# A change to a kernel

A Trainium2 kernel in raw Bass. Each change is traced through the code before it is run; then its result is given, and at the end why.

## The inputs

From the reference program:

~~~python
kernel_name = 'mk_vit_tower_postln_d1_tok_img256_r4_991035'
~~~

The reference program's inputs, by name, type and shape:

~~~text
x: float32 [16, 3, 128, 128]
L0_tok_conv_w: float32 [64, 3, 16, 16]
L0_tok_conv_b: float32 [64]
L0_tok_ln_w: float32 [64]
L0_tok_ln_b: float32 [64]
L0_tok_qkv_w: float32 [192, 64]
L0_tok_qkv_b: float32 [192]
L0_tok_proj_w: float32 [64, 64]
L0_tok_proj_b: float32 [64]
L0_tok_ff_w1: float32 [256, 64]
L0_tok_ff_b1: float32 [256]
L0_tok_ff_w2: float32 [64, 256]
L0_tok_ff_b2: float32 [64]
L0_attn_Wq: float32 [64, 64]
L0_attn_bq: float32 [64]
L0_attn_Wk: float32 [64, 64]
L0_attn_bk: float32 [64]
L0_attn_Wv: float32 [64, 64]
L0_attn_bv: float32 [64]
L0_attn_beta: float32 [2]
L0_ffn_ln1_w: float32 [64]
L0_ffn_ln2_w: float32 [64]
L0_ffn_wq: float32 [64, 64]
L0_ffn_wk: float32 [32, 64]
L0_ffn_wv: float32 [32, 64]
L0_ffn_wo: float32 [64, 64]
L0_ffn_router_w: float32 [8, 64]
L0_ffn_w1: float32 [8, 170, 64]
L0_ffn_w2: float32 [8, 64, 170]
L0_ffn_w3: float32 [8, 170, 64]
~~~

## The kernel

This version passes the check below. Parts that the changes do not touch are left out, as marked.

~~~python
import math
from contextlib import ExitStack
import concourse.bass as bass
from concourse import mybir
ALU = mybir.AluOpType
ACT = mybir.ActivationFunctionType
AX = mybir.AxisListType.X
F32 = mybir.dt.float32
F32R = mybir.dt.float32r
BF16 = mybir.dt.bfloat16
P = 128
B, C, IMG, PATCH = 16, 3, 128, 16
GRID = IMG // PATCH
N = GRID * GRID
D = 64
HALF = 64
COLS = B * N * D // P
HC = COLS // 2
KCH = C * PATCH * PATCH // P
W8 = B // 2
HEADS, HD = 8, 8
SLOTS = HEADS // 2
FF = 256
FH, FHD, FKV = 4, 16, 2
NE, HID = 8, 170
REST = HID - P
PER_REST = P // REST
RESTS = -(-NE // PER_REST)
CH = RESTS + NE
# ... lines 30 to 34 left out
DOWN_AT = [D * n for n in range(CH + 1)]
# ... lines 36 to 42 left out
PACK_C = dict(aq=P, ak=P, av=P, centring=P, abq=1, abk=1, abv=D, beta=2, cosines=2 * N,
              fq=P, fq_turned=P, fk=P, fk_turned=P, fv=2 * FKV * FHD, fo=P, router=NE, rope_cos=N, rope_sin=N,
# ... lines 45 to 56 left out
def build(nc, x0, x1, pack_a, pack_b, pack_c, pack_d, pack_e, out):
    with ExitStack() as ctx:
        def sb(name, shape, dt=F32):
            return ctx.enter_context(nc.sbuf_tensor(name, shape, dt))
        made = {}
        def sem(name):
            if name not in made:
                made[name] = ctx.enter_context(nc.semaphore(name))
            return made[name]
        idle_bf = sb("idle_bf", [P, 512], BF16)
        PS = ctx.enter_context(nc.psum_tensor("PS", [P, 8, 512], F32))
# ... lines 68 to 73 left out
        down_w = sb("down_w", [P, DOWN_AT[CH]])
        def a(name):
            return A[:, columns(PACK_A, name)]
        def b(name):
            return Bp[:, columns(PACK_B, name)]
        def c(name):
            return Cp[:, columns(PACK_C, name)]
# ... lines 81 to 87 left out
        means = sb("means", [P, DOWN_AT[CH] // D])
# ... lines 89 to 98 left out
        pos_b = sb("pos_b", [P, N])
        proj_bias = sb("proj_bias", [P, 1])
        h0 = sb("h0", [P, COLS])
        hidden = shared_f[:, :].rearrange("q (m s c) -> q m s c", m=2, s=2)
        f1 = sb("f1", [P, COLS])
        h2 = sb("h2", [P, COLS])
        h3 = sb("h3", [P, COLS])
# ... lines 106 to 113 left out
        attended = sb("attended", [P, COLS])
        bias = sb("bias", [P, N])
        q2_bias = sb("q2_bias", [P, 1])
# ... lines 117 to 127 left out
        h4 = sb("h4", [P, COLS])
        h4n = kf
        h4f = h0
# ... lines 131 to 135 left out
        causal_bf = sb("causal_bf", [P, 8 * N], BF16)
        ident_bf = sb("ident_bf", [P, P], BF16)
        attended3 = attended
        h5 = f1
        h45 = attended
        h5n = normed
        parts = sb("parts", [P, W8, 2, N])
        xf = sb("xf", [P, 2, 2, HC], F32R)
# ... lines 144 to 163 left out
        def const(value):
            n = CONSTS.index(value)
            return consts[:, n:n + 1]
# ... lines 167 to 172 stand in the diff
            return t[:, g * HC:(g + 1) * HC]
        def vo_part(h2, p, g):
            return vo[HALF * h2:HALF * h2 + HALF, p, 4 * g:4 * g + 4, :, h2, 0:HD]
        def vo3_part(h2, p, g):
            return vo3[HALF * h2:HALF * h2 + HALF, p, 4 * g:4 * g + 4, :, h2, 0:FHD]
# ... lines 178 to 186 left out
        REST_BANKS = (4, 7)
        HIGH_AFTER = 1
        PARTS_AT = 5
# ... lines 190 to 195 stand in the diff
        @block.sync
        def _(sp):
# ... lines 198 to 204 left out
            sp.dma_start(Cp[:, :], pack_c).then_inc(sem("pack_c_loaded"), 16)
            sp.dma_start(down_w[:, :], pack_e).then_inc(sem("down_w_loaded"), 16)
# ... lines 207 to 213 left out
        def _(pe):
            mm, tp = nc.tensor.matmul, nc.tensor.transpose
            ident = a("ident")
            def stay_awake(n, bank, cols=512):
                for _ in range(n):
                    mm(PS[:, bank, 0:cols], idle_bf[:, 0:P], idle_bf[:, 0:cols], start=True, stop=True)
            def conv_products(g, n):
                pe.wait_ge(sem(f"x_loaded{g}_{n}"), 16)
                piece = x1_sb if g else x0_sb
                for k in range(2):
                    for s in range(2):
                        m = mm(PS[HALF * s:HALF * s + HALF, 4 + g, 0:HC], x0_sb[:, n, PAIR + k * D:PAIR + (k + 1) * D],
# ... lines 226 to 232 stand in the diff
                    t = mm(PS[:, CENTRED_BANKS[g], (u % 2) * P:(u % 2 + 1) * P], emb[:, u * P:(u + 1) * P], a("centring"),
                           start=True, stop=True)
# ... lines 235 to 240 left out
            def ffn_up(name, src, u_banks, g):
                pe.wait_ge(sem(name + "_in"), g + 1)
                for m in range(2):
                    for s in range(2):
                        r = slice(HALF * s, HALF * s + HALF)
                        t = mm(PS[:, u_banks[g] + s, m * HC:(m + 1) * HC], b("ff1")[r, m * P:(m + 1) * P],
                               src[r, g * HC:(g + 1) * HC], start=True, stop=True)
                t.then_inc(sem(name + "_up"), 1)
            def ffn_down(name, g, bank):
                for m in range(2):
                    pe.wait_ge(sem(name + "_gelu"), 2 * g + m + 1)
                    for s in range(2):
                        r = slice(HALF * s, HALF * s + HALF)
                        t = mm(PS[r, bank, 0:HC], b("ff2")[:, m * D:(m + 1) * D],
                               hidden[:, m, s, g * HC:(g + 1) * HC], start=(m == 0), stop=(m == 1))
                t.then_inc(sem(name + "_down"), 1)
            def values(src, w, wide, bank, g):
                for u in (2 * g, 2 * g + 1):
                    at = (u % 2) * 2 * wide
                    t = mm(PS[:, bank, at:at + 2 * wide], src[:, u * P:(u + 1) * P], w, start=True, stop=True)
# ... lines 261 to 267 stand in the diff
                values(f1, b("wv"), D, 4 + g, g).then_inc(sem("v1_mm"), 1)
            def scores1(w):
# ... lines 270 to 280 left out
            def turn1(w):
# ... lines 282 to 284 left out
                if w >= 2:
                    pe.wait_ge(sem("att1_probs"), w - 1)
# ... lines 287 to 289 left out
            def mix1(w):
# ... lines 291 to 293 left out
                pe.wait_ge(sem("att1_probs"), w + 1)
# ... lines 295 to 303 left out
            def mixed_to_features(name, bank, g):
                pe.wait_ge(sem(name + "_divided"), g + 1)
                for k in range(2):
                    t = tp(PS[:, bank, k * P:(k + 1) * P], s2[:, (2 * g + k) * P:(2 * g + k + 1) * P], ident)
                t.then_inc(sem(name + "_back"), 1)
            def project1(g):
# ... lines 310 to 316 stand in the diff
            conv_products(0, 1)
            stay_awake(1, 3)
            conv_products(0, 2)
            stay_awake(2, 3, 256)
# ... lines 321 to 327 left out
            ffn_up("ffn1", h0, (0, 2), 0)
            centre_embedding(1)
            mm(PS[:, 2, 0:1], b("proj"), b("bv"), start=True, stop=True).then_inc(sem("proj_bv"), 1)
            ffn_down("ffn1", 0, FFN1_BANKS[0])
            stay_awake(1, 3)
# ... lines 333 to 339 stand in the diff
            ffn_down("ffn1", 1, FFN1_BANKS[1])
            scores1(1)
# ... lines 342 to 346 left out
            turn1(1)
            for w in range(3, W8):
# ... lines 349 to 382 stand in the diff
                        r = slice(HALF * s, HALF * s + HALF)
                        t = mm(PS[r, 4 * g, (w % 4) * N:(w % 4 + 1) * N], q2[r, w * N:(w + 1) * N],
                               k2[r, w * N:(w + 1) * N], start=False, stop=True, skip_group_check=True)
                t.then_inc(sem("att2_scores"), 1)
            def values2(g):
                for u in (2 * g, 2 * g + 1):
                    t = mm(PS[:, 4 * g + 2, (u % 2) * HC:(u % 2 + 1) * HC], h3[:, u * P:(u + 1) * P], values_and_centring,
                           start=True, stop=True)
                t.then_inc(sem("v2_mm"), 1)
            def mix2(g):
                pe.wait_ge(sem("v2_ready"), g + 1)
                pe.wait_ge(sem("att2_probs"), g + 1)
                for u in (2 * g, 2 * g + 1):
                    for s in range(2):
                        for p in range(2):
                            r = slice(HALF * p, HALF * p + HALF)
                            at = ((u % 2) * 2 + s) * (D + 1)
# ... lines 400 to 422 stand in the diff
            turn_h4(1)
            turned_pair(0, ("fq", "fq_turned"))
# ... lines 425 to 433 stand in the diff
                        t = mm(PS[HALF * s:HALF * s + HALF, 4 * g + hg, (w % 4) * P:(w % 4 + 1) * P],
                               q3[rows, w * N:(w + 1) * N], k3_heads[rows, w].rearrange("q h n -> q (h n)"),
                               start=False, stop=True, skip_group_check=True)
# ... lines 437 to 444 left out
            def mix3(i):
# ... lines 446 to 450 left out
                for k in range(2):
                    for s in range(2):
                        for p in range(2):
                            of, w = 2 * k + p, 4 * g + 2 * k + p
                            at = ((2 * k + s) * FKV + ch) * wide
                            t = mm(PS[HALF * p:HALF * p + HALF, 3 + 4 * g, at:at + wide],
                                   probs[:, i % 2, of * P + s * HALF:of * P + (s + 1) * HALF],
# ... lines 458 to 466 stand in the diff
                pe.wait_ge(sem("att3_ready"), g + 1)
                for u in (2 * g, 2 * g + 1):
                    t = mm(PS[:, 4 * g, (u % 2) * P:(u % 2 + 1) * P], attended3[:, u * P:(u + 1) * P], c("fo"),
                           start=False, stop=True, skip_group_check=True)
# ... lines 471 to 565 left out
            pe.wait_ge(sem("masks_made"), 3)
# ... lines 567 to 608 left out
        def _(act):
            f = nc.scalar.activation
            def bring_table(func):
                f(table_use[:, :], const(1.0), func)
# ... lines 613 to 617 left out
            def gelus(name, u_banks, g, between=None):
                act.wait_ge(sem(name + "_up"), g + 1)
                for m in range(2):
                    if m == 1 and between:
                        between()
# ... lines 623 to 635 stand in the diff
            f(std[:, 0:4], sq_sums[:, 0:4], ACT.Sqrt, scale=1.0 / D, bias=const(EPS)).then_inc(sem("ln0_std"), 1)
            bring_table(ACT.Gelu_apprx_tanh)
# ... lines 638 to 644 stand in the diff
                    t = f(q_groups[:, 4 * g:4 * g + 4, h, :], PS[:, QKV_AT[g][0][0], 0:HC].rearrange("q (w n) -> q w n", n=N), ACT.Identity,
                          scale=b("group_mask")[:, h:h + 1], bias=b("bq")[:, h:h + 1])
                t.then_inc(sem("q1_act"), 1)
            def last_slot1(g):
                act.wait_ge(sem("kf_ready"), g + 1)
                f(k_slots[:, 4 * g:4 * g + 4, SLOTS - 1, :], half(kf, g).rearrange("q (w n) -> q w n", n=N), ACT.Copy,
                  scale=b("slot_mask")[:, SLOTS - 1:SLOTS]).then_inc(sem("k1_act"), 1)
# ... lines 652 to 659 left out
            act.wait_ge(sem("vo_set"), 3)
            values1(0)
# ... lines 662 to 669 stand in the diff
                    act.wait_ge(sem("att1_mixed"), w - 1)
                f(probs[:, w % 2, :], PS[:, w % 2, :], ACT.Exp, scale=scale1).then_inc(sem("att1_probs"), 1)
                if w == 0:
                    queries1(1)
                if w == 1:
# ... lines 675 to 686 stand in the diff
                    .then_inc(sem("q2_act"), 1)
            for g in range(2):
# ... lines 689 to 692 left out
            for g in range(2):
                act.wait_ge(sem("ln1_in"), g + 1)
                f(half(squares, g), half(sum2, g), ACT.Square).then_inc(sem("ln1_squared"), 1)
                at = slice(4 * g, 4 * g + 4)
                act.wait_ge(sem("ln1_sq_sum"), g + 1)
                f(std_rms[:, at], sq_sums[:, at], ACT.Sqrt, scale=(1.0 + EPS_RMS) / D, bias=const(EPS_RMS * EPS))\
# ... lines 699 to 705 stand in the diff
                act.wait_ge(sem("kr_ready"), g + 1)
                for h in range(2):
                    t = f(k3_heads[:, 4 * g:4 * g + 4, h, :], half(kr, g).rearrange("q (w n) -> q w n", n=N),
                          ACT.Copy, scale=c("fhead_mask")[:, h:h + 1])
# ... lines 710 to 719 left out
            def probabilities3(i):
# ... lines 721 to 723 left out
                f(probs[:, i % 2, :], PS[:, 2 + 4 * (i % 2), :], ACT.Exp, scale=scale3).then_inc(sem("att3_probs"), 1)
# ... lines 725 to 751 left out
            for n in range(2 * CH):
# ... lines 753 to 767 left out
                if n == ROUTE_TURN - 1:
                    act.wait_ge(sem("routes_turned"), 1)
                    f(route_rows[:, :], PS[:, ROUTED_BANK, :], ACT.Copy).then_inc(sem("route_rows_made"), 1)
            for e in range(NE):
# ... lines 772 to 774 left out
                f(spread_w[:, e % 4, :], PS[:, SPREAD_BANKS[e], :], ACT.Copy).then_inc(sem("routes_out"), 1)
            for g in range(2):
# ... lines 777 to 779 left out
                f(half(squares, g), half(h6, g), ACT.Square).then_inc(sem("lnf_squared"), 1)
            roots("lnf", std, 1.0 / D, EPS)
            rows = out.rearrange("(s u p) n d -> s (p n) u d", s=2, p=2)
            for g in range(2):
                act.wait_ge(sem("out_normed"), g + 1)
                act.dma_start(rows[1][:, 2 * g:2 * g + 2], tiles(out_sb).rearrange("q (u s) d -> q u s d", s=2)[:, 2 * g:2 * g + 2, 1])\
                    .then_inc(sem("stored"), 16)
# ... lines 787 to 796 stand in the diff
            for h2_ in range(2):
                pool.wait_ge(sem("vo_set"), h2_ + 1)
                g_.memset(vo[HALF * h2_:HALF * h2_ + HALF, :, :, :, h2_, HD:HD + 1], 1.0).then_inc(sem("vo_set"), 1)
            pool.wait_ge(sem("vo_set"), 3)
            g_.memset(vo3[:, :, :, :, :, :], 0.0).then_inc(sem("vo_set"), 1)
            for h2_ in range(2):
                pool.wait_ge(sem("vo_set"), h2_ + 4)
                g_.memset(vo3[HALF * h2_:HALF * h2_ + HALF, :, :, :, h2_, FHD:FHD + 1], 1.0).then_inc(sem("vo_set"), 1)
            pool.wait_ge(sem("vo_set"), 6)
            pool.wait_ge(sem("ln0_sq_sum"), 2)
            g_.tensor_scalar(std[:, 4:8], sq_sums[:, 4:8], 1.0 / D, EPS, ALU.mult, ALU.add).then_inc(sem("variance"), 1)
            pool.wait_ge(sem("variance"), 1)
            g_.tensor_tensor(rstd[:, 4:8], std[:, 4:8], minus_half[:, 4:8], ALU.pow).then_inc(sem("ln0_rstd"), 1)
            pool.wait_ge(sem("pack_a_loaded"), 16)
            pool.wait_ge(sem("pack_c_loaded"), 16)
            g_.tensor_scalar(router_s[:, :], c("router"), a("ln2"), None, ALU.mult).then_inc(sem("router_made"), 1)
            pool.wait_ge(sem("router_made"), 1)
            g_.tensor_copy(router_parts[:, 0], router_s[:, :]).then_inc(sem("router_made"), 1)
            pool.wait_ge(sem("router_made"), 2)
            g_.tensor_tensor(router_parts[:, 1], router_s[:, :], router_parts[:, 0].bitcast(F32),
                             ALU.subtract).then_inc(sem("router_made"), 1)
# ... lines 818 to 823 stand in the diff
            g_.tensor_tensor(rstd[:, :], std[:, :], minus_half[:, :], ALU.pow).then_inc(sem("ln1_rstd"), 2)
# ... lines 825 to 830 stand in the diff
                g_.tensor_scalar(std_rms[:, at], sq_sums[:, at], EPS_RMS, None, ALU.add).then_inc(sem("variance"), 1)
                pool.wait_ge(sem("variance"), 3 + g)
                g_.tensor_tensor(rstd_rms[:, at], std_rms[:, at], minus_half[:, at], ALU.pow).then_inc(sem("rms2_rstd"), 1)
            g_.tensor_copy(pick_rest[:, :, :].rearrange("k t (n j) -> k (t n) j", n=PER_REST),
                           c("pick_rest").unsqueeze(2).to_broadcast([P, 2 * RESTS * PER_REST, REST]))
            g_.tensor_copy(pick[:, :, :].rearrange("k e (s d) -> k e s d", d=D),
                           c("pick").rearrange("k (e s) -> k e s", s=2).unsqueeze(3).to_broadcast([P, NE, 2, D]))\
                .then_inc(sem("masks_made"), 1)
            def pair(dst, x0, x1, op):
# ... lines 840 to 844 left out
            pair("shift", "logits", spread("top"), ALU.subtract).then_inc(sem("logits_read"), 1)
            pool.wait_ge(routed, 3)
            pair("below1", "rank1", spread("first_rank"), ALU.subtract).then_inc(helped, 1)
            pool.wait_ge(sem("router_silu"), 2)
            pool.wait_ge(routed, 4)
            pair("minus_exp", "silu_minus", small["over_plus"][:, :, :], ALU.mult).then_inc(helped, 1)
# ... lines 851 to 857 left out
            pair("weights", "chosen", spread("rtotal"), ALU.mult).then_inc(helped, 1)
# ... lines 859 to 861 left out
            g_.tensor_copy(route_parts[:, :, :, 0, :].bitcast(F32R), four).then_inc(helped, 1)
            pool.wait_ge(helped, 7)
            g_.tensor_tensor(route_parts[:, :, :, 1, :], four, route_parts[:, :, :, 0, :], ALU.subtract).then_inc(sem("route_split"), 1)
            def sum_pair(dst, other):
                g_.tensor_tensor(product[:, dst], product[:, dst], product[:, other], ALU.add).then_inc(sem("pairs_summed"), 1)
# ... lines 867 to 874 left out
            sum_pair(0, 4)
        @block.vector
# ... lines 877 to 886 stand in the diff
                block_sums(name, w, n)
                return less_means(name, w, n)
            def sum_squares(name, g):
                ve.wait_ge(sem(name + "_squared"), g + 1)
                v.reduce_sum(sq_sums[:, 4 * g:4 * g + 4], tiles(squares)[:, 4 * g:4 * g + 4], AX)\
                    .then_inc(sem(name + "_sq_sum"), 1)
            def invert(name, g, dst, src):
                ts = slice(4 * g, 4 * g + 4)
                ve.wait_ge(sem(name + "_std"), g + 1)
                v.reciprocal(dst[:, ts], src[:, ts]).then_inc(sem(name + "_rstd"), 1)
            def scale(name, g, dst, src, by):
                ts = slice(4 * g, 4 * g + 4)
# ... lines 899 to 901 left out
            def normalised0(g):
                ts = slice(4 * g, 4 * g + 4)
                ve.wait_ge(sem("ln0_rstd"), g + 1)
                v.tensor_tensor(tiles(normed)[:, ts], PS[:, CENTRED_BANKS[g], 0:HC].rearrange("q (t d) -> q t d", d=D),
                                rstd[:, ts].unsqueeze(2).to_broadcast([P, 4, D]), ALU.mult).then_inc(sem("ln0_normed"), 1)
            def place0(g):
                ve.wait_ge(sem("emb_turned"), g + 1)
                v.scalar_tensor_tensor(out=half(h0, g).rearrange("q (w n) -> q w n", n=N),
                                       in0=PS[:, 4 + g, 0:HC].rearrange("q (w n) -> q w n", n=N), scalar=a("ln_w"),
                                       in1=pos_b[:, :].unsqueeze(1).to_broadcast([P, W8 // 2, N]),
                                       op0=ALU.mult, op1=ALU.add).then_inc(sem("ffn1_in"), 1)
            def centre_values2():
# ... lines 914 to 926 stand in the diff
                if g == 1:
                    ve.wait_ge(sem("v1_mm"), 2)
                v.tensor_scalar(half(kf, g), PS[:, bank, at:at + HC], b("bk"), None, ALU.add).then_inc(sem("kf_ready"), 1)
# ... lines 930 to 941 left out
            def shift(name, rows, n):
# ... lines 943 to 946 left out
                v.reduce_max(tops, rows, AX).then_inc(sem(name + "_top"), 1)
# ... lines 948 to 951 left out
            def divide(name, bank, g, heads, size):
                ve.wait_ge(sem(name + "_mixed"), (4 if name == "att1" else 2) * (g + 1))
                mix = PS[:, bank, 0:4 * heads * (size + 1)].rearrange("q (w h d) -> q w h d", w=4, h=heads)
                rec = r1[:, 4 * g:4 * g + 4, 0:heads]
                v.reciprocal(rec, mix[:, :, :, size]).then_inc(sem(name + "_recip"), 1)
                ve.wait_ge(sem(name + "_recip"), g + 1)
                v.tensor_tensor(on[:, 4 * g:4 * g + 4, :].rearrange("q w (h d) -> q w h d", h=heads), mix[:, :, :, 0:size],
# ... lines 959 to 976 stand in the diff
            first_slots1(0, range(3))
            for w in range(W8):
                bank = SCORE_BANKS[w % 2]
                shift("att1", PS[:, bank:bank + 2, 0:HC].rearrange("q b (h n) -> q b h n", n=N), w)
# ... lines 981 to 983 left out
                if w == 2:
                    keys1(1)
# ... lines 986 to 1020 stand in the diff
                ve.wait_ge(sem("att2_scores"), g + 1)
                v.reduce_max(s2_top[:, ts], rows, AX).then_inc(sem("att2_top"), 1)
                ve.wait_ge(sem("att2_top"), g + 1)
                v.tensor_tensor(tiles(s2_shift)[:, ts], rows, s2_top[:, ts].unsqueeze(2).to_broadcast([P, 4, N]),
                                ALU.subtract).then_inc(sem("att2_shifted"), 1)
            for g in range(2):
                ve.wait_ge(sem("v2_mm"), g + 1)
                v.tensor_tensor(v2[:, 4 * g:4 * g + 4, 0:D].rearrange("q (u s) d -> q u s d", s=2),
                                two_products(g, 0).rearrange("q u (s d) -> q u s d", s=2),
                                c("abv").unsqueeze(1).unsqueeze(1).to_broadcast([P, 2, 2, D]), ALU.add).then_inc(sem("v2_ready"), 1)
            def divide2(g):
                ts = slice(4 * g, 4 * g + 4)
                mixed2 = PS[:, 4 * g + 3, 0:4 * (D + 1)].rearrange("q (t d) -> q t d", d=D + 1)
                ve.wait_ge(sem("att2_mixed"), g + 1)
                v.reciprocal(r2[:, ts], mixed2[:, :, D]).then_inc(sem("att2_recip"), 1)
                ve.wait_ge(sem("att2_recip"), g + 1)
                v.tensor_tensor(tiles(o2)[:, ts], mixed2[:, :, 0:D], r2[:, ts].unsqueeze(2).to_broadcast([P, 4, D]),
                                ALU.mult).then_inc(sem("o2_ready"), 1)
            def residual2(g):
                ve.wait_ge(sem("o2_ready"), g + 1)
                v.tensor_tensor(half(sum2, g).rearrange("q (u c) -> q u c", u=2), two_products(g, 1),
                                half(o2, g).rearrange("q (u c) -> q u c", u=2), ALU.add).then_inc(sem("ln1_in"), 1)
            def normalised1(g):
                invert("rms1", g, rstd_rms, std_rms)
                scale("rms1", g, h4n, sum2, rstd_rms).then_inc(sem("h4n_ready"), 1)
# ... lines 1046 to 1053 left out
            cos = c("rope_cos").unsqueeze(1).to_broadcast([P, 4, N])
            sin = c("rope_sin").unsqueeze(1).to_broadcast([P, 4, N])
            for g in range(2):
                cols = slice(g * HC, (g + 1) * HC)
# ... lines 1058 to 1064 stand in the diff
                        t.then_inc(sem("rope_k"), 1)
                        ve.wait_ge(sem("rope_k"), g + 1)
                        v.tensor_tensor(half(kr, g), rope[:, 0, cols], rope[:, 1, cols], ALU.add).then_inc(sem("kr_ready"), 1)
                t.then_inc(sem("rope_q"), 1)
            def shift3(i):
                g, hg = i // 2, i % 2
                shift("att3", PS[:, 4 * g + hg, :].rearrange("q (b h n) -> q b h n", b=2, n=N), i)
            def normalised(g):
                ts = slice(4 * g, 4 * g + 4)
                ve.wait_ge(sem("rms2_rstd"), g + 1)
                v.tensor_tensor(tiles(h5n)[:, ts], PS[:, 4 * g, 0:HC].rearrange("q (t d) -> q t d", d=D),
                                rstd_rms[:, ts].unsqueeze(2).to_broadcast([P, 4, D]), ALU.mult).then_inc(sem("rms2_normed"), 1)
            def low_part(g):
                ts = slice(4 * g, 4 * g + 4)
# ... lines 1079 to 1081 left out
            def turned_copy(g):
                ve.wait_ge(sem("parts_turned"), g + 1)
                v.tensor_copy(xf[:, g, 0, :], PS[:, TURNED_BANKS[0][g], 0:HC]).then_inc(sem("xf_ready0"), 1)
            def residual(g):
                v.tensor_tensor(half(h45, g), PS[:, 4 * g, 0:HC], half(h4, g), ALU.add).then_inc(sem("h45_ready"), 1)
# ... lines 1087 to 1098 stand in the diff
            turned_copy(0)
            sum_squares("rms2", 1)
            residual(0)
# ... lines 1102 to 1112 left out
            for n in range(2 * CH):
# ... lines 1114 to 1116 left out
                v.tensor_tensor(hh[:, ch, :, g * HC:(g + 1) * HC], PS[:, UP_BANKS[n % UPBUF][1], :].rearrange("q (s c) -> q s c", s=2),
                                gate[:, n % UPBUF, :].rearrange("q (s c) -> q s c", s=2), ALU.mult).then_inc(sem("hh_ready"), 1)
# ... lines 1119 to 1148 left out
                if n == ROUTE_AT + 7:
                    ve.wait_ge(helped, 3)
                    v.scalar_tensor_tensor(out=small["rank2"][:, :, :], in0=small["more"][:, :, :], scalar=0.0, in1=rank,
                                           op0=ALU.is_equal, op1=ALU.mult).then_inc(routed, 1)
# ... lines 1153 to 1156 left out
                if n == ROUTE_AT + 9:
                    ve.wait_ge(helped, 5)
                    v.scalar_tensor_tensor(out=small["chosen"][:, :, :], in0=small["below"][:, :, :], scalar=0.0,
                                           in1=small["minus_exp"][:, :, :], op0=ALU.is_equal, op1=ALU.mult).then_inc(routed, 1)
                    ve.wait_ge(routed, 10)
                    sum_of("total", "chosen").then_inc(routed, 1)
                if n == ROUTE_AT + 10:
                    ve.wait_ge(routed, 11)
                    v.scalar_tensor_tensor(out=few["total_eps"][:, :], in0=few["sum"][:, :], scalar=1e-9, in1=few["total"][:, :],
                                           op0=ALU.mult, op1=ALU.add).then_inc(routed, 1)
                    ve.wait_ge(routed, 12)
                    v.reciprocal(few["rtotal"][:, :], few["total_eps"][:, :]).then_inc(routed, 1)
# ... lines 1169 to 1181 stand in the diff
                v.tensor_tensor(hh[0:used, t // 2, t % 2, :], PS[0:used, REST_SPREAD_BANKS[t], :], hh[0:used, t // 2, t % 2, :], ALU.mult)\
                    .then_inc(sem("rest_weighted"), 1)
            for t in range(4):
                weight_rest(t)
            for e in range(NE):
# ... lines 1187 to 1193 left out
                if e == 5:
                    ve.wait_ge(sem("expert_weighted"), 6)
                    v.tensor_tensor(product[:, 4], product[:, 4], product[:, 5], ALU.add).then_inc(sem("experts_summed"), 1)
            ve.wait_ge(sem("expert_weighted"), NE)
            v.tensor_tensor(summed[:, :], product[:, 6], product[:, 7], ALU.add).then_inc(sem("experts_summed"), 1)
            ve.wait_ge(sem("experts_summed"), 2)
            ve.wait_ge(sem("pairs_summed"), 4)
            v.tensor_tensor(summed[:, :], summed[:, :], product[:, 0], ALU.add).then_inc(sem("experts_summed"), 1)
            ve.wait_ge(sem("experts_summed"), 3)
            def total_of(g):
                ve.wait_ge(sem("rest_mm"), g + 1)
                v.tensor_tensor(half(total, g), half(PS[:, REST_BANKS[g], :], g), half(summed, g), ALU.add)\
# ... lines 1206 to 1212 stand in the diff
            residual_of(0)
            residual_of(1)
            for g in range(2):
                sum_squares("lnf", g)
            for g in range(2):
                invert("lnf", g, rstd, std)
                ts = slice(4 * g, 4 * g + 4)
                ve.wait_ge(sem("lnf_rstd"), g + 1)
                v.tensor_tensor(tiles(out_sb)[:, ts], tiles(h6)[:, ts],
                                rstd[:, ts].unsqueeze(2).to_broadcast([P, 4, D]), ALU.mult).then_inc(sem("out_normed"), 1)
def layouts(np, t):
# ... lines 1224 to 1241 left out
    pos = np.arange(N, dtype=np.float32)[:, None]
# ... lines 1243 to 1247 left out
    pack_a = pack(PACK_A, dict(
        ident=np.eye(P, dtype=np.float32), conv_b=col(w("L0_tok_conv_b")),
# ... lines 1250 to 1264 left out
    cosines = np.concatenate([np.cos(two_pi * dist / np.float32(period)) for period in (24.0, 720.0)], axis=1)
# ... lines 1266 to 1275 left out
    pack_c = pack(PACK_C, dict(
        aq=diag(w("L0_attn_Wq").T), ak=diag(w("L0_attn_Wk").T), av=diag(w("L0_attn_Wv").T),
        centring=np.kron(np.eye(2), np.eye(D) - 1.0 / D).astype(np.float32),
        abq=col(w("L0_attn_bq")), abk=col(w("L0_attn_bk")), abv=row(w("L0_attn_bv")), beta=row(w("L0_attn_beta")),
        cosines=both(cosines.astype(np.float32)),
        fq=diag(wq.reshape(D, D).T), fq_turned=diag(wq[:, turned].reshape(D, D).T),
# ... lines 1282 to 1291 left out
    down = np.zeros((P, DOWN_AT[CH]), np.float32)
# ... lines 1293 to 1316 left out
~~~

## The check

Each version is built for the chip and then run in the instruction-level simulator with its race detector on. The run must end, and the outputs must be finite and agree with the reference within bounds. A version can fail by a data race, a semaphore race, a deadlock, NaN or inf, wrong values, a read of memory that it has not written, or a refusal by the build. The simulator fills memory that was never written with NaN and refuses most reads of bytes that still belong to an earlier tile. The race detector takes semaphore waits and drains, with what follows from them, as order. Queue order serves between TensorE's matmuls and transposes, except in the row-tile case below; on another engine it does not order a compute instruction's write after an earlier compute instruction's read, whatever the distance. It also counts as data races, when nothing orders them, two engines on one PSUM bank and 32-partition quadrant, reads included; two matmuls from different row tiles of one tiling mode into one bank and quadrant; and two Pool instructions in which different Q7 cores both read or both write the same 16 partitions, the cores being counted from each operand's start partition. A wait on an engine's compute instruction covers its earlier compute instructions. Most reads of SBUF or PSUM bytes last written under another tensor's name are refused, padding included.

## Change 1, to the kernel above

~~~diff
--- before.py
+++ after.py
@@ -167,6 +167,8 @@
         values_and_centring = Cp[:, columns(PACK_C, "av").start:columns(PACK_C, "centring").stop]
         def two_products(g, k):
             return PS[:, 4 * g + 2, :].rearrange("q (u k c) -> q u k c", u=2, k=2)[:, :, k]
+        ident_r = sb("ident_r", [P, P], F32R)
+        bias_parts = sb("bias_parts", [P, 2, N], F32R)
         def tiles(t):
             return t[:, :].rearrange("q (t d) -> q t d", d=D)
         def half(t, g):
@@ -190,6 +192,7 @@
         ROUTE_AT = 6
         ROUTE_TURN = 2 * CH - 2
         CENTRED_BANKS = (6, 7)
+        TURNED_PAIR_BANKS = ((2, 6), (4, 5))
         QKV_AT = (((0, 0), (1, 0), (4, 0)), ((1, 0), (5, HC), (5, 0)))
         FFN1_BANKS = (6, 1)
         block = ctx.enter_context(nc.Block())
@@ -226,7 +229,7 @@
                                piece[:, n, (2 * k + s) * HC:(2 * k + s + 1) * HC],
                                start=(n == 0 and k == 0), stop=(n == KCH // 2 - 1 and k == 1))
                 if n == KCH // 2 - 1:
-                    m.then_inc(sem(f"conv_summed{g}"), 1)
+                    m.then_inc(sem("conv_summed"), 1)
             def centre_embedding(g):
                 pe.wait_ge(sem(f"emb_ready{g}"), 1)
                 for u in (2 * g, 2 * g + 1):
@@ -261,7 +264,7 @@
                 return t
             def queries_keys1(g):
                 (q_bank, q_at), (k_bank, k_at), _ = QKV_AT[g]
-                pe.wait_ge(sem(f"f1_ready{g}"), 1)
+                pe.wait_ge(sem("f1_ready"), g + 1)
                 mm(PS[:, q_bank, q_at:q_at + HC], b("wq"), half(f1, g), start=True, stop=True).then_inc(sem("q1_mm"), 1)
                 mm(PS[:, k_bank, k_at:k_at + HC], b("wk"), half(f1, g), start=True, stop=True).then_inc(sem("k1_mm"), 1)
             def values1(g):
@@ -310,7 +313,7 @@
                 pe.wait_ge(sem("att1_ready"), g + 1)
                 mm(PS[:, 2 + g, 0:HC], b("proj"), half(attended, g),
                    start=True, stop=True).then_inc(sem("proj_mm"), 1)
-            pe.wait_ge(sem("idle_made"), 1)
+            pe.wait_ge(sem("set_up"), 1)
             stay_awake(7, 3)
             conv_products(0, 0)
             stay_awake(1, 3)
@@ -333,7 +336,7 @@
             queries_keys1(0)
             turn_embedding(1)
             values1(0)
-            pe.wait_ge(sem("proj_bias_made"), 1)
+            pe.wait_ge(sem("biases_made"), 2)
             ffn_up("ffn1", h0, (0, 2), 1)
             pe.wait_ge(sem("vo_set"), 3)
             scores1(0)
@@ -349,34 +352,32 @@
                 scores1(w)
                 turn1(w - 1)
                 mix1(w - 2)
+            pe.wait_ge(sem("att1_probs"), W8 - 1)
+            mixed_to_features("att1", 0, 0)
             turn1(W8 - 1)
             mix1(W8 - 2)
-            mixed_to_features("att1", 0, 0)
             mix1(W8 - 1)
             project1(0)
+            stay_awake(1, 7)
             mixed_to_features("att1", 1, 1)
-            stay_awake(1, 7)
+            ffn_up("ffn2", h2, (4, 2), 0)
             project1(1)
-            ffn_up("ffn2", h2, (4, 0), 0)
-            ffn_up("ffn2", h2, (4, 0), 1)
-            for g in range(2):
-                ffn_down("ffn2", g, 6 + g)
+            ffn_down("ffn2", 0, 6)
+            ffn_up("ffn2", h2, (4, 2), 1)
+            def queries_keys2(g):
+                pe.wait_ge(sem("h3_ready"), g + 1)
+                mm(PS[:, 4 * g, 0:HC], c("aq"), half(h3, g), start=True, stop=True).then_inc(sem("q2_mm"), 1)
+                mm(PS[:, 4 * g + 1, 0:HC], c("ak"), half(h3, g), start=True, stop=True).then_inc(sem("k2_mm"), 1)
             def turn2(g):
                 pe.wait_ge(sem("att2_shifted"), g + 1)
                 for u in (2 * g, 2 * g + 1):
                     t = tp(PS[:, 4 * g + 1, (u % 2) * P:(u % 2 + 1) * P], s2_shift[:, u * P:(u + 1) * P], ident)
                 t.then_inc(sem("att2_turned"), 1)
-            pe.wait_ge(sem("pack_c_loaded"), 16)
-            for g in range(2):
-                pe.wait_ge(sem("h3_ready"), g + 1)
-                cols = slice(g * HC, (g + 1) * HC)
-                mm(PS[:, 4 * g, 0:HC], c("aq"), h3[:, cols], start=True, stop=True).then_inc(sem("q2_mm"), 1)
-                mm(PS[:, 4 * g + 1, 0:HC], c("ak"), h3[:, cols], start=True, stop=True).then_inc(sem("k2_mm"), 1)
-            pe.wait_ge(sem("bias_made"), 2)
-            for g in range(2):
+            def scores2(g):
                 pe.wait_ge(sem("q2_act"), g + 1)
-                mm(PS[:, 4 * g, 0:HC].rearrange("q (w n) -> q w n", n=N), ident, bias[:, :].unsqueeze(1).to_broadcast([P, 4, N]),
-                   start=True, stop=True, skip_group_check=True)
+                for n in range(2):
+                    mm(PS[:, 4 * g, 0:HC].rearrange("q (w n) -> q w n", n=N), ident_r[:, :],
+                       bias_parts[:, n].unsqueeze(1).to_broadcast([P, 4, N]), start=(n == 0), stop=(n == 1), skip_group_check=True)
                 pe.wait_ge(sem("k2_dve"), g + 1)
                 for w in range(4 * g, 4 * g + 4):
                     for s in range(2):
@@ -400,23 +401,35 @@
                             t = mm(PS[r, 4 * g + 3, at:at + D + 1], p2[r, u, s * HALF:(s + 1) * HALF],
                                    v2[r, 2 * u + s, :], start=True, stop=True)
                 t.then_inc(sem("att2_mixed"), 1)
-            turn2(0)
+            def open_scores3(i):
+                mm(PS[:, 4 * (i // 2) + i % 2, :], ident_bf[:, :], causal_bf[:, :], start=True, stop=True, skip_group_check=True)
+            pe.wait_ge(sem("pack_c_loaded"), 16)
+            queries_keys2(0)
+            ffn_down("ffn2", 1, 7)
+            pe.wait_ge(sem("bias_step"), 4)
+            scores2(0)
+            queries_keys2(1)
             pe.wait_ge(sem("v2_centred"), 2)
             values2(0)
+            scores2(1)
+            turn2(0)
+            values2(1)
             turn2(1)
-            values2(1)
             mix2(0)
             mix2(1)
-            stay_awake(6, 1)
+            pe.wait_ge(sem("masks_made"), 2)
+            open_scores3(0)
+            open_scores3(1)
+            stay_awake(4, 5)
             def turn_h4(g):
                 pe.wait_ge(sem("h4n_ready"), g + 1)
                 for u in (2 * g, 2 * g + 1):
-                    t = tp(PS[:, 4 * g, (u % 2) * P:(u % 2 + 1) * P], h4n[:, u * P:(u + 1) * P], ident)
+                    t = tp(PS[:, 3 + 4 * g, (u % 2) * P:(u % 2 + 1) * P], h4n[:, u * P:(u + 1) * P], ident)
                 t.then_inc(sem("h4_turned"), 1)
             def turned_pair(g, pair):
                 pe.wait_ge(sem("h4f_ready"), g + 1)
                 for n, name in enumerate(pair):
-                    t = mm(PS[:, 1 + 4 * g + (pair[0] == "fq"), n * HC:(n + 1) * HC], c(name), half(h4f, g), start=True, stop=True)
+                    t = mm(PS[:, TURNED_PAIR_BANKS[g][pair[0] == "fq"], n * HC:(n + 1) * HC], c(name), half(h4f, g), start=True, stop=True)
                 t.then_inc(sem("qk3_mm"), 1)
             turn_h4(0)
             turned_pair(0, ("fk", "fk_turned"))
@@ -425,9 +438,10 @@
             turned_pair(1, ("fk", "fk_turned"))
             turned_pair(1, ("fq", "fq_turned"))
             def scores3(g, hg):
-                mm(PS[:, 4 * g + hg, :], ident_bf[:, :], causal_bf[:, :], start=True, stop=True, skip_group_check=True)
                 pe.wait_ge(sem("q3_ready"), g + 1)
                 pe.wait_ge(sem("k3_ready"), g + 1)
+                if g == 1:
+                    open_scores3(2 + hg)
                 for w in range(4 * g, 4 * g + 4):
                     for s in range(2):
                         rows = slice(HALF * s + 32 * hg, HALF * s + 32 * hg + 32)
@@ -458,9 +472,9 @@
                                    vo3[:, p, (w // 2) * 2 + s, ch].rearrange("q e d -> q (e d)"), start=True, stop=True)
                 t.then_inc(sem("att3_mixed"), 1)
             def open3(g):
-                pe.wait_ge(sem("h4_ready"), g + 1)
-                mm(PS[:, 4 * g, 0:HC], ident, half(h4, g), start=True, stop=True, skip_group_check=True)
-            pe.wait_ge(sem("masks_made"), 2)
+                pe.wait_ge(sem("h4_split"), 2 * (g + 1))
+                for n in range(2):
+                    mm(PS[:, 4 * g, 0:HC], ident_r[:, :], xf[:, g, n], start=(n == 0), stop=(n == 1), skip_group_check=True)
             def values3(g):
                 values(h4f, c("fv"), FKV * FHD, 3 + 4 * g, g).then_inc(sem("v3_mm"), 1)
             def output3(g):
@@ -623,13 +637,13 @@
                     f(hidden[:, m, :, g * HC:(g + 1) * HC],
                       PS[:, u_banks[g]:u_banks[g] + 2, m * HC:(m + 1) * HC],
                       ACT.Gelu_apprx_tanh, bias=b("ff1_b")[:, m:m + 1]).then_inc(sem(name + "_gelu"), 1)
-            act.wait_ge(sem("consts_made"), 1)
+            act.wait_ge(sem("set_up"), 2)
             bring_table(ACT.Sqrt)
             def squares0(g):
                 act.wait_ge(sem("emb_centred"), g + 1)
                 f(half(squares, g), PS[:, CENTRED_BANKS[g], 0:HC], ACT.Square).then_inc(sem("ln0_squared"), 1)
             act.wait_ge(sem("pack_a_loaded"), 16)
-            act.wait_ge(sem("conv_summed0"), 1)
+            act.wait_ge(sem("conv_summed"), 1)
             f(half(emb, 0), PS[:, 4, 0:HC], ACT.Identity, bias=a("conv_b")).then_inc(sem("emb_ready0"), 1)
             squares0(0)
             act.wait_ge(sem("ln0_sq_sum"), 1)
@@ -638,7 +652,7 @@
             act.wait_ge(sem("pack_b_loaded"), 16)
             gelus("ffn1", (0, 2), 0, lambda: squares0(1))
             act.wait_ge(sem("ffn1_down"), 1)
-            f(half(f1, 0), PS[:, FFN1_BANKS[0], 0:HC], ACT.Identity, bias=b("ff2_b")).then_inc(sem("f1_ready0"), 1)
+            f(half(f1, 0), PS[:, FFN1_BANKS[0], 0:HC], ACT.Identity, bias=b("ff2_b")).then_inc(sem("f1_ready"), 1)
             def queries1(g):
                 act.wait_ge(sem("q1_mm"), g + 1)
                 for h in range(2):
@@ -662,8 +676,11 @@
             gelus("ffn1", (0, 2), 1)
             bring_table(ACT.Exp)
             act.wait_ge(sem("ffn1_down"), 2)
-            f(half(f1, 1), PS[:, FFN1_BANKS[1], 0:HC], ACT.Identity, bias=b("ff2_b")).then_inc(sem("f1_ready1"), 1)
+            f(half(f1, 1), PS[:, FFN1_BANKS[1], 0:HC], ACT.Identity, bias=b("ff2_b")).then_inc(sem("f1_ready"), 1)
             scale1 = float(HD) ** -0.5
+            def attended_copy1(g):
+                act.wait_ge(sem("att1_back"), g + 1)
+                f(half(attended, g), PS[:, g, 0:HC], ACT.Copy).then_inc(sem("att1_ready"), 1)
             for w in range(W8):
                 act.wait_ge(sem("att1_turned"), w + 1)
                 if w >= 2:
@@ -675,12 +692,13 @@
                     last_slot1(1)
                 if w == 2:
                     values1(1)
-            for g in range(2):
-                act.wait_ge(sem("att1_back"), g + 1)
-                f(half(attended, g), PS[:, g, 0:HC], ACT.Copy).then_inc(sem("att1_ready"), 1)
-            for g in range(2):
-                gelus("ffn2", (4, 0), g)
-            act.wait_ge(sem("bias_made"), 2)
+                if w == W8 - 2:
+                    attended_copy1(0)
+            bring_table(ACT.Gelu_apprx_tanh)
+            attended_copy1(1)
+            for g in range(2):
+                gelus("ffn2", (4, 2), g)
+            act.wait_ge(sem("q2_bias_made"), 1)
             for g in range(2):
                 act.wait_ge(sem("q2_mm"), g + 1)
                 f(half(q2, g), PS[:, 4 * g, 0:HC], ACT.Identity, scale=float(D) ** -0.5, bias=q2_bias[:, :])\
@@ -699,7 +717,7 @@
                     .then_inc(sem("rms1_std"), 1)
             for g in range(2):
                 act.wait_ge(sem("h4_turned"), g + 1)
-                f(half(h4f, g), PS[:, 4 * g, 0:HC], ACT.Copy, scale=c("ln1")).then_inc(sem("h4f_ready"), 1)
+                f(half(h4f, g), PS[:, 3 + 4 * g, 0:HC], ACT.Copy, scale=c("ln1")).then_inc(sem("h4f_ready"), 1)
                 if g == 0:
                     bring_table(ACT.Exp)
             for g in range(2):
@@ -787,10 +805,10 @@
         @block.gpsimd
         def _(pool):
             g_ = nc.gpsimd
-            g_.memset(idle_bf[:, :], 0.0).then_inc(sem("idle_made"), 1)
+            g_.memset(idle_bf[:, :], 0.0).then_inc(sem("set_up"), 1)
             for n, value in enumerate(CONSTS):
                 t = g_.memset(consts[:, n:n + 1], value)
-            t.then_inc(sem("consts_made"), 1)
+            t.then_inc(sem("set_up"), 1)
             g_.memset(minus_half[:, :], -0.5)
             g_.memset(v2[:, :, D:D + 1], 1.0)
             g_.memset(vo[:, :, :, :, :, :], 0.0).then_inc(sem("vo_set"), 1)
@@ -818,6 +836,18 @@
             g_.tensor_copy(causal_bf[:, :].rearrange("q (t n) -> q t n", t=4),
                            c("causal").unsqueeze(1).to_broadcast([P, 4, 2 * N])).then_inc(sem("masks_made"), 1)
             g_.tensor_copy(ident_bf[:, :], a("ident")).then_inc(sem("masks_made"), 1)
+            g_.tensor_copy(ident_r[:, :], a("ident"))
+            g_.tensor_scalar(q2_bias[:, :], c("abq"), float(D) ** -0.5, None, ALU.mult).then_inc(sem("q2_bias_made"), 1)
+            for k in range(2):
+                cosines = c("cosines")[:, k * N:(k + 1) * N]
+                t = g_.tensor_scalar(cosines, cosines, c("beta")[:, k:k + 1], None, ALU.mult)
+            t.then_inc(sem("bias_step"), 1)
+            pool.wait_ge(sem("bias_step"), 1)
+            g_.tensor_tensor(bias[:, :], c("cosines")[:, 0:N], c("cosines")[:, N:2 * N], ALU.add).then_inc(sem("bias_step"), 1)
+            pool.wait_ge(sem("bias_step"), 2)
+            g_.tensor_copy(bias_parts[:, 0], bias[:, :]).then_inc(sem("bias_step"), 1)
+            pool.wait_ge(sem("bias_step"), 3)
+            g_.tensor_tensor(bias_parts[:, 1], bias[:, :], bias_parts[:, 0].bitcast(F32), ALU.subtract).then_inc(sem("bias_step"), 1)
             pool.wait_ge(sem("ln1_sq_sum"), 2)
             g_.tensor_scalar(std[:, :], sq_sums[:, :], 1.0 / D, EPS, ALU.mult, ALU.add).then_inc(sem("variance"), 1)
             pool.wait_ge(sem("variance"), 2)
@@ -825,6 +855,11 @@
             for g in range(2):
                 pool.wait_ge(sem("rope_q"), g + 1)
                 g_.tensor_tensor(half(q3, g), half(rope[:, 2], g), half(rope[:, 3], g), ALU.add).then_inc(sem("q3_ready"), 1)
+            for g in range(2):
+                pool.wait_ge(sem("h4_ready"), g + 1)
+                g_.tensor_copy(xf[:, g, 0], half(h4, g)).then_inc(sem("h4_split"), 1)
+                pool.wait_ge(sem("h4_split"), 2 * g + 1)
+                g_.tensor_tensor(xf[:, g, 1], half(h4, g), xf[:, g, 0].bitcast(F32), ALU.subtract).then_inc(sem("h4_split"), 1)
             for g in range(2):
                 at = slice(4 * g, 4 * g + 4)
                 pool.wait_ge(sem("rms2_sq_sum"), g + 1)
@@ -877,10 +912,10 @@
         def _(ve):
             v = nc.vector
             def block_sums(name, w, n):
-                v.reduce_sum(means[:, 0:n], w.rearrange("q (n d) -> q n d", d=D), AX).then_inc(sem(name + "_sum"), 1)
+                v.reduce_sum(means[:, 0:n], w.rearrange("q (n d) -> q n d", d=D), AX).then_inc(sem("block_sums"), 1)
             def less_means(name, w, n):
                 blocks = w.rearrange("q (n d) -> q n d", d=D)
-                ve.wait_ge(sem(name + "_sum"), 1)
+                ve.wait_ge(sem("block_sums"), 1 + ("av", "abv", "down").index(name))
                 return v.scalar_tensor_tensor(out=blocks, in0=means[:, 0:n].unsqueeze(2).to_broadcast([P, n, D]),
                                               scalar=-1.0 / D, in1=blocks, op0=ALU.mult, op1=ALU.add)
             def centre(name, w, n):
@@ -914,13 +949,6 @@
                 centre("av", c("av"), 2).then_inc(sem("v2_centred"), 1)
                 ve.wait_ge(sem("v2_centred"), 1)
                 centre("abv", c("abv"), 1).then_inc(sem("v2_centred"), 1)
-            def make_bias():
-                v.tensor_scalar(q2_bias[:, :], c("abq"), float(D) ** -0.5, None, ALU.mult)
-                v.tensor_scalar(bias[:, :], c("cosines")[:, N:2 * N], c("beta")[:, 1:2], None, ALU.mult)\
-                    .then_inc(sem("bias_made"), 1)
-                ve.wait_ge(sem("bias_made"), 1)
-                v.scalar_tensor_tensor(out=bias[:, :], in0=c("cosines")[:, 0:N], scalar=c("beta")[:, 0:1], in1=bias[:, :],
-                                       op0=ALU.mult, op1=ALU.add).then_inc(sem("bias_made"), 1)
             def keys1(g):
                 ve.wait_ge(sem("k1_mm"), g + 1)
                 bank, at = QKV_AT[g][1]
@@ -959,18 +987,18 @@
                                 rec.unsqueeze(3).to_broadcast([P, 4, heads, size]), ALU.mult)\
                     .then_inc(sem(name + "_divided"), 1)
             ve.wait_ge(sem("pack_a_loaded"), 16)
-            v.tensor_scalar(pos_b[:, :], a("pos"), a("ln_b"), None, ALU.add).then_inc(sem("pos_b_made"), 1)
+            v.tensor_scalar(pos_b[:, :], a("pos"), a("ln_b"), None, ALU.add).then_inc(sem("biases_made"), 1)
             sum_squares("ln0", 0)
             invert("ln0", 0, rstd, std)
             normalised0(0)
-            ve.wait_ge(sem("pos_b_made"), 1)
+            ve.wait_ge(sem("biases_made"), 1)
             place0(0)
-            ve.wait_ge(sem("conv_summed1"), 1)
+            ve.wait_ge(sem("conv_summed"), 2)
             v.tensor_scalar(half(emb, 1), PS[:, 5, 0:HC], a("conv_b"), None, ALU.add).then_inc(sem("emb_ready1"), 1)
             sum_squares("ln0", 1)
             ve.wait_ge(sem("pack_b_loaded"), 16)
             ve.wait_ge(sem("proj_bv"), 1)
-            v.tensor_tensor(proj_bias[:, :], PS[:, 2, 0:1], b("bp"), ALU.add).then_inc(sem("proj_bias_made"), 1)
+            v.tensor_tensor(proj_bias[:, :], PS[:, 2, 0:1], b("bp"), ALU.add).then_inc(sem("biases_made"), 1)
             normalised0(1)
             keys1(0)
             place0(1)
@@ -986,35 +1014,38 @@
                     first_slots1(1, range(3))
                 if w == 3:
                     values1(1)
-                if w == 4:
-                    ve.wait_ge(sem("pack_c_loaded"), 16)
-                    centre_values2()
-                if w == 5:
-                    make_bias()
                 if w == 6:
                     divide("att1", 4, 0, HEADS, HD)
             ve.wait_ge(sem("up_w_loaded"), 16)
             v.tensor_scalar(up_hi[:, :], up_w[:, :], a("ln2"), None, ALU.mult).then_inc(sem("up_high"), 1)
+            ve.wait_ge(sem("pack_c_loaded"), 16)
+            centre_values2()
             divide("att1", 5, 1, HEADS, HD)
-            ve.wait_ge(sem("proj_bias_made"), 1)
+            ve.wait_ge(sem("biases_made"), 2)
             ve.wait_ge(sem("up_high"), 1)
-            for g in range(2):
+            def residual1(g):
                 ve.wait_ge(sem("proj_mm"), g + 1)
                 v.scalar_tensor_tensor(out=half(h2, g), in0=PS[:, 2 + g, 0:HC], scalar=proj_bias[:, 0:1],
                                        in1=half(h0, g), op0=ALU.add, op1=ALU.add).then_inc(sem("ffn2_in"), 1)
+            def up_low(g):
                 up = slice(g * CH * P, (g + 1) * CH * P)
                 v.scalar_tensor_tensor(out=up_lo[:, up], in0=up_w[:, up], scalar=a("ln2"), in1=up_hi[:, up].bitcast(F32),
                                        op0=ALU.mult, op1=ALU.subtract).then_inc(sem("up_split"), 1)
-            ve.wait_ge(sem("v2_centred"), 2)
-            ve.wait_ge(sem("down_w_loaded"), 16)
-            block_sums("down", down_w[:, :], DOWN_AT[CH] // D)
-            for g in range(2):
+            def ffn2_out(g):
                 ve.wait_ge(sem("ffn2_down"), g + 1)
                 v.scalar_tensor_tensor(out=half(h3, g), in0=PS[:, 6 + g, 0:HC], scalar=b("ff2_b"),
                                        in1=half(h2, g), op0=ALU.add, op1=ALU.add).then_inc(sem("h3_ready"), 1)
-            for g in range(2):
+            def keys2(g):
                 ve.wait_ge(sem("k2_mm"), g + 1)
                 v.tensor_scalar(half(k2, g), PS[:, 4 * g + 1, 0:HC], c("abk"), None, ALU.add).then_inc(sem("k2_dve"), 1)
+            residual1(0)
+            up_low(0)
+            residual1(1)
+            ffn2_out(0)
+            up_low(1)
+            keys2(0)
+            ffn2_out(1)
+            keys2(1)
             for g in range(2):
                 ts = slice(4 * g, 4 * g + 4)
                 rows = PS[:, 4 * g, 0:HC].rearrange("q (w n) -> q w n", n=N)
@@ -1058,7 +1089,7 @@
                 for n in range(4):
                     ve.wait_ge(sem("qk3_mm"), 2 * g + n // 2 + 1)
                     t = v.tensor_tensor(rope[:, n, cols].rearrange("q (w n) -> q w n", n=N),
-                                        PS[:, 1 + 4 * g + n // 2, (n % 2) * HC:(n % 2 + 1) * HC].rearrange(
+                                        PS[:, TURNED_PAIR_BANKS[g][n // 2], (n % 2) * HC:(n % 2 + 1) * HC].rearrange(
                                             "q (w n) -> q w n", n=N),
                                         sin if n % 2 else cos, ALU.mult)
                     if n == 1:
@@ -1087,12 +1118,15 @@
             shift3(0)
             shift3(1)
             scale("ln1", 0, h4, sum2, rstd).then_inc(sem("h4_ready"), 1)
+            ve.wait_ge(sem("v2_centred"), 2)
+            ve.wait_ge(sem("down_w_loaded"), 16)
+            block_sums("down", down_w[:, :], DOWN_AT[CH] // D)
             shift3(2)
+            divide("att3", 3, 0, FH, FHD)
             scale("ln1", 1, h4, sum2, rstd).then_inc(sem("h4_ready"), 1)
-            divide("att3", 3, 0, FH, FHD)
             shift3(3)
+            sum_squares("rms2", 0)
             less_means("down", down_w[:, :], DOWN_AT[CH] // D).then_inc(sem("down_centred"), 1)
-            sum_squares("rms2", 0)
             normalised(0)
             divide("att3", 7, 1, FH, FHD)
             low_part(0)
@@ -1169,13 +1203,13 @@
                 if n in (ROUTE_AT + 11, ROUTE_AT + 12):
                     g = n - ROUTE_AT - 11
                     ts = slice(4 * g, 4 * g + 4)
-                    v.reduce_sum(means[:, ts], tiles(h45)[:, ts], AX).then_inc(sem("h45_sum"), 1)
+                    v.reduce_sum(means[:, ts], tiles(h45)[:, ts], AX).then_inc(sem("h45_step"), 1)
                 if n in (ROUTE_AT + 13, ROUTE_AT + 14):
                     g = n - ROUTE_AT - 13
                     ts = slice(4 * g, 4 * g + 4)
-                    ve.wait_ge(sem("h45_sum"), g + 1)
+                    ve.wait_ge(sem("h45_step"), g + 1)
                     v.scalar_tensor_tensor(out=tiles(h45)[:, ts], in0=means[:, ts].unsqueeze(2).to_broadcast([P, 4, D]),
-                                           scalar=-1.0 / D, in1=tiles(h45)[:, ts], op0=ALU.mult, op1=ALU.add).then_inc(sem("h45_centred"), 1)
+                                           scalar=-1.0 / D, in1=tiles(h45)[:, ts], op0=ALU.mult, op1=ALU.add).then_inc(sem("h45_step"), 1)
             def weight_rest(t):
                 used = REST * len(experts_of(t // 2))
                 ve.wait_ge(sem("rests_spread"), t + 1)
@@ -1206,7 +1240,7 @@
                     .then_inc(sem("total_ready"), 1)
             def residual_of(g):
                 ve.wait_ge(sem("total_turned"), g + 1)
-                ve.wait_ge(sem("h45_centred"), g + 1)
+                ve.wait_ge(sem("h45_step"), g + 3)
                 v.tensor_tensor(half(h6, g), PS[:, FINAL_BANKS[g], 0:HC], half(h45, g), ALU.add).then_inc(sem("h6_ready"), 1)
             total_of(0)
             total_of(1)
~~~

### Trace

1. Hunks in order.
   - New tiles ident_r [P,P] and bias_parts [P,2,N], both F32R. New TURNED_PAIR_BANKS ((2,6),(4,5)).
   - Renames: conv_summed0/1 to conv_summed, f1_ready0/1 to f1_ready, idle/consts to set_up, pos_b/proj_bias to biases_made.
   - PE tail of attention 1: mixed_to_features(0) moves ahead of turn1(7). ffn2 up banks become (4,2), and the ffn2 and attention 2 halves interleave.
   - scores2 opens with two F32R matmuls. open_scores3 moves up for banks 0 and 1, and turn_h4 goes to banks 3 and 7.
   - open3 reads xf. ACT: attended_copy1, table load, q2_bias_made.
   - Pool: ident_r, q2_bias, bias chain, h4 split. DVE: block_sums, reordered residual1/ffn2_out/keys2, moved centring, h45_step.

2. Can a merged semaphore be met by different increments? set_up is incremented only by Pool: idle memset 1, last const 2; PE waits 1, ACT waits 2. conv_summed comes only from PE, and `conv_products(0, 2)` is the last for g=0 (KCH//2-1 = 2). The g=1 calls lie in omitted lines. f1_ready comes only from ACT, biases_made only from DVE (pos_b 1, proj_bias 2). block_sums is DVE: av 1, abv 2, down 3, and the index formula gives 1, 2, 3. h45_step: sums 1 and 2, waits 1 and 2, centred 3 and 4, and residual_of waits 3 and 4. All have one incrementing engine and matching counts.

3. Attention 1 tail: can it deadlock? PE finishes scores1(7), turn1(6), mix1(5), then waits att1_probs 7. ACT w=6 needs att1_turned 7 and att1_mixed 5; both are issued. mixed_to_features then needs att1_divided 1. DVE divides at w=6 with att1_mixed 4, before shift 7, so it needs nothing from turn1(7). ACT then waits att1_back 1 before w=7; the transpose is already ahead of turn1(7). No cycle. Bank 0 last held w=6 scores, and probs 7 says ACT has read them.

4. stay_awake(1, 7) now precedes the second divide wait. Could DVE still read bank 7 for w=6? mix1(7) waits att1_probs 8, which follows turn1(7) of the shifted scores. The shifted result exists only after DVE read the bank, although turn1's own wait is omitted.

5. ffn2 banks. ffn_up(0) writes 4 and 5 after ffn2_in 1; residual1(0) stands behind divide 4 and divide 5 on DVE. project1(1) uses bank 3. ffn_up(1) writes 2 and 3 after ffn2_in 2, which follows both residual reads of banks 2 and 3. ffn_down(0) uses 6, ffn_down(1) uses 7. ACT reads 4-5, then 2-3, through the same tuple. DVE residual1(1) needs proj_mm 2, issued before ffn_down(0). No hold-up there.

6. Attention 2 by halves. queries_keys2(0) overwrites banks 0 and 1; att1_ready 1 and 2 were waited in project1. DVE keys2(0) comes before ffn2_out(1), and k2_mm 1 is issued before ffn_down(1), so it moves. scores2(0) waits q2_act 1 and k2_dve 1; ACT gets there after gelu g=1, whose ffn_up was issued earlier. queries_keys2(1) uses banks 4 and 5, freed by ffn2_gelu 2. values2(0) uses bank 2, freed by gelu 4; values2(1) uses bank 6, freed by h3_ready 1. mix2 uses 3 (gelu 4) and 7 (h3_ready 2). turn2(0) on bank 1 follows k2_dve 1. For row tiles, ffn_up(1) s=1 and mix2(0) share bank 3, but the gelu wait proves the former complete.

7. DVE's v2_centred 2 wait moved far down. Does `c("abv")` get read unordered? Its read follows `ve.wait_ge(sem("v2_mm"), g + 1)`, and PE issued values2 after v2_centred 2. That orders it transitively. centre_values2 itself has the pack_c wait in front.

8. Pool bias chain. pack_a and pack_c were waited earlier. Both products end at bias_step 1, the sum is 2, high part 3, low part 4, each behind a wait. The wait on 1 covers the k=0 product. PE waits 4, which also covers ident_r, an earlier Pool instruction. q2_bias has its own count, and ACT waits it. Operands are SBUF, all 128 partitions, with no PSUM on Pool, so legal. High plus remainder times an exact 1.0 keeps the value. Both matmul operands are F32R, the second with start=False. The sum equals the old formula.

9. open_scores3(0) and (1) write banks 0 and 1 early. Bank 0 was last read for att2_shifted 1 (waited in turn2(0)), bank 1 for att2_probs 1 (waited in mix2(0)). masks_made 2 precedes. stay_awake(4, 5) follows att2_probs 2. The opened banks must survive until scores3(0, .): turn_h4 now uses 3 and 7, and the pairs use 2, 6, 4, 5. None touches 0 or 1. Whether an omitted PE line writes them cannot be told.

10. The pair of g=0 fq lands in bank 6, which residual2(1) reads. The order shown is turn_h4(1), then turned_pair(0, fq), and turn_h4(1) waits h4n_ready 2. h4n of g=1 scales sum2 of g=1, so residual2(1) is done. Bank 2 is safe by h4n_ready 1 likewise, banks 3 and 7 by divide2 behind the same chain. g=1 pairs in 4 and 5 are safe by att2_shifted 2 and att2_probs 2. Rope reads use index n//2, matching fk then fq. open_scores3(2+hg) follows q3_ready 2 and k3_ready 2, after the rope reads of 4 and 5.

11. h4 split: counts 1, 2, 3, 4; Pool waits 1 and 3; PE waits 2 and 4. h4_ready 1 stands behind shift3(0), so bank 0 is free; h4_ready 2 behind shift3(2), bank 4. xf is later rewritten by turned_copy after parts_turned, a PE event later than open3's reads. The writer of xf part 1 is omitted. Pool needs h4_ready 2 before the rms2 work; DVE issues that scale before sum_squares("rms2", 0). divide("att3", 3, 0) now precedes it and needs only att3_mixed 2; PE's driver order there is omitted.

12. means: block_sums down follows v2_centred 2, and less_means waits block_sums 3. No printed write intervenes. Before h45 sums reuse means, rms2_rstd 2 follows sum_squares("rms2", 1), which stands behind less_means.

13. New space is 1 KiB per partition, small. Nothing printed fails. The riskiest access is the g=0 fq pair in bank 6, closed by turn_h4(1)'s `pe.wait_ge(sem("h4n_ready"), g + 1)`; next is the long-open banks 0 and 1, which rest partly on omitted lines. The forecast is that the version will pass.

Verdict before the run: it passes the check (chance of passing: 82 in 100).

### Result

The version passed the check. It also gave the right result on a Trainium2 chip.

## Why change 1 passed

A near version failed with a data race:

~~~text
PsumBankConflict: PSUM bank conflict (core 0): PE WRITE(PS) and the earlier DVE READ(PS) both use PSUM bank 4, partitions 0-31, and nothing orders them: the earlier instruction is DVE instruction #80 and engine PE is only synchronized with DVE instructions through #78.
Prior Instruction I-1281 : DVE TensorTensor wait:S[qk3_mm]>=3 out=[dt.float32@shared_f_set+768:[[2048, 128], [1, 256]]] in=[dt.float32@PS_set+2304:[[4096, 128], [1, 256]], dt.float32@pack_c_sb_set+1484:[[1721, 128], [0, 4], [1, 64]]] op=AluOpType.mult  update:S[rope_k]++1
[cut]
~~~

From that version to this one:

~~~diff
--- before.py
+++ after.py
@@ -439,8 +439,8 @@
             turned_pair(1, ("fq", "fq_turned"))
             def scores3(g, hg):
+                pe.wait_ge(sem("q3_ready"), g + 1)
+                pe.wait_ge(sem("k3_ready"), g + 1)
                 if g == 1:
                     open_scores3(2 + hg)
-                pe.wait_ge(sem("q3_ready"), g + 1)
-                pe.wait_ge(sem("k3_ready"), g + 1)
                 for w in range(4 * g, 4 * g + 4):
                     for s in range(2):
~~~

The easiest place to break is the mask product that opens each score bank of the last attention. For g=1 the "fk" pair goes to bank 4 and the "fq" pair to bank 5, by `TURNED_PAIR_BANKS = ((2, 6), (4, 5))`. DVE reads both for the rope, and `open_scores3(2)` and `open_scores3(3)` then overwrite them. Here `pe.wait_ge(sem("q3_ready"), g + 1)` and the `k3_ready` wait stand before `open_scores3(2 + hg)`. Pool raises `q3_ready` to 2 only after `rope_q` 2, which DVE's last rope product of g=1 gives, so all four reads are done.

The near version opened the bank first. Its message names a PE write and DVE instruction #80, which waits `qk3_mm` >= 3, reads at `PS_set+2304` (4·512 + 256, the second half of bank 4) and increments `rope_k`. That is the n=1 product of g=1. PE was ordered with DVE only through #78. The write is likely that of `open_scores3(2)`; the message gives no id for it. The rule comes from the message and from the PSUM page of the Trainium skill: two engines on one bank and quadrant must be ordered, reads included.

Banks 0 and 1 can be opened early, since `turn_h4(0)` now writes bank 3 in place of 0 and the g=0 pairs use 2 and 6 in place of 1 and 2.

The trace in hindsight. The forecast was right. Step 10 decided it: "open_scores3(2+hg) follows q3_ready 2 and k3_ready 2, after the rope reads of 4 and 5", exactly the order that the near version lacked. Step 13 ranked bank 6 as riskiest, while the near run's message names bank 4.

Step 4 rested on left-out lines for turn1's wait and for the score banks, step 9 on unseen PE lines for banks 0 and 1, and step 11 on the unseen writer of `xf` part 1 and the PE driver order. The pass settles these for the checker, and the chip run gave the right result.

To carry over. When an opening matmul that needs no fresh operand is moved or split from its group, check that the wait protecting the last reader of its PSUM bank still stands before that matmul, not only before the matmuls that need the awaited data.
